# A change to a kernel

A Trainium2 kernel in raw Bass. Each change is traced through the code before it is run; then its result is given, and at the end why.

## The inputs

The reference program's inputs, by name, type and shape:

~~~text
x: float32 [1250, 768]
src: int32 [41250]
dst: int32 [41250]
L0_gnn_Wsrc: float32 [2, 768, 768]
L0_gnn_bsrc: float32 [2, 768]
L0_gnn_Wdst: float32 [2, 768, 768]
L0_gnn_bdst: float32 [2, 768]
L0_gnn_attn: float32 [2, 8, 96]
L0_gnn_ln_w: float32 [2, 768]
L0_gnn_ln_b: float32 [2, 768]
L0_gnn_on_w: float32 [768]
L0_gnn_on_b: float32 [768]
L0_mix_W_qkv: float32 [768, 2304]
L0_mix_b_qkv: float32 [2304]
L0_mix_W_out: float32 [768, 768]
L0_mix_b_out: float32 [768]
L0_ffn_in_weight: float32 [384, 768]
L0_ffn_in_bias: float32 [384]
L0_ffn_out_weight: float32 [384, 768]
~~~

## The kernel

This version passes the check below. Parts that the changes do not touch are left out, as marked.

~~~python
from contextlib import ExitStack, contextmanager
import concourse.bass as bass
from concourse import mybir
F32, BF16, I32 = mybir.dt.float32, mybir.dt.bfloat16, mybir.dt.int32
ALU, ACT, AX = mybir.AluOpType, mybir.ActivationFunctionType, mybir.AxisListType
P = 128
N, D, E = 1250, 768, 41250
LAYERS, H = 2, 8
HD = D // H
NT = -(-N // P)
FULL = N // P
LAST = N - FULL * P
KC = D // P
HALF = D // 2
# ... lines 15 to 23 left out
TILE_BITS = 7
UNROLL = 4
S = 32
QS = P // S
QS_BITS = 2
NS = NT * QS
TILES = (E + NS * (P - 1)) // P
NM = -(-TILES // G)
COLS = -(-NM * G // P)
SLOTS = COLS * P
# ... lines 34 to 36 left out
THIRD, THIRD_BITS = 171, 9
BANK = 512
# ... lines 39 to 44 left out
PAIRS = D // P
HID = 384
HC = HID // P
# ... lines 48 to 51 left out
    def __init__(self, engine, sem, at=0):
        self.engine, self.sem, self.at = engine, sem, at
    def __call__(self, instruction):
        self.at = self.at + 1
# ... lines 56 to 58 left out
    def sb(name, shape, dtype=F32):
        return ctx.enter_context(nc.sbuf_tensor(name, shape, dtype))
    return sb
@contextmanager
def signals(nc, names):
    with ExitStack() as ctx:
        sems = [ctx.enter_context(nc.semaphore(name)) for name in names]
        yield sems
        with nc.Block() as block:
            @block.sync
            def _(sp):
                for s in sems:
                    sp.sem_clear(s)
# ... lines 72 to 77 left out
def over(ap, n):
    return ap.unsqueeze(1).broadcast_to([ap.shape[0], n, ap.shape[1]])
# ... lines 80 to 82 left out
    def __init__(self, sb, name, sems, count=NT):
        self.count = count
        self.stats = sb(name + "_stats", [P, 2 * count, 6])
        self.mean = sb(name + "_mean", [P, count])
        self.dev = sb(name + "_dev", [P, count, 4])
        self.var = sb(name + "_var", [P, count])
        self.rstd = sb(name + "_rstd", [P, count])
        self.work = sb(name + "_work", [P, count])
        self.stats_done, self.order, self.applied = sems
# ... lines 92 to 237 left out
def stretches():
    out = []
    for j in range(G):
        at = j * NM
        while at < (j + 1) * NM:
            n = min((j + 1) * NM, (at // P + 1) * P) - at
# ... lines 244 to 250 stand in the diff
        return nc.dram_tensor(name, shape, dtype).ap()
    return dict(
        nc=nc,
        ident=sb("ident", [P, P]),
        iota_p=sb("iota_p", [P, 1]),
        node_of=sb("node_of", [P, 1]),
        split_of=sb("split_of", [P, 1]),
        iota_row=sb("iota_row", [P, P]),
        nodes=sb("nodes", [P, NT, D]),
# ... lines 260 to 263 left out
        src_index=sb("src_index", [P, NM + UNROLL, G], I32),
# ... lines 265 to 276 left out
        global_rows=dram("global_rows", [2 + SLOTS * P]),
        block_list=dram("block_list", [SLOTS], I32),
        table=dram("table", [NT * P, TX]),
        x_mix=dram("x_mix", [P, NT * D]),
        late_mixed=dram("late_mixed", [P, KC * LATE * P]),
# ... lines 282 to 289 left out
JOINED, ALONE = ((0, 1), (2, 3)), (4, 5)
# ... lines 291 to 294 left out
def places_of(nc, engine, places, m, macros, count=NS):
# ... lines 296 to 302 left out
def attend_signals(nc):
    return [nc.alloc_semaphore("at_" + s) for s in (*AT_SIGNALS, *(f"{s}{b}" for s in ("local_loaded", "flags_loaded", "gathered") for b in range(UNROLL)))]
class Ahead:
    def __init__(self, nc, sb):
        self.room = sb("ah_room", [P, 2 * G * TX])
        self.w_src, self.w_loaded = self.room[:, 0:KC * D].rearrange("p (c n) -> p c n", c=KC), nc.alloc_semaphore("ah_w_loaded")
        self.rows = [self.room[:, b * G * TX:(b + 1) * G * TX].rearrange("p (j x) -> p j x", j=G) for b in range(2)]
        self.place = [sb(f"ah_place{b}", [SP_ROWS, ME], BF16) for b in range(2)]
        self.index = [sb(f"ah_index{b}", [P, G], I32) for b in range(UNROLL)]
        self.attn_rows, self.attn_size, self.attn_sign = sb("ah_attn_rows", [KC, P]), sb("ah_attn_size", [P, KC]), sb("ah_attn_sign", [P, KC])
        self.cont_b, self.ends = sb("ah_cont_b", [P, 1], BF16), sb("ah_ends", [P, 2])
        self.pair_sign, self.sign_mask = sb("ah_pair_sign", [P, KC]), sb("ah_sign_mask", [P, KC, H])
def attend(layer, ahead, sums, table, local_rows, run_flags, src_index, dst_local, first_dst, still_first, block_of, sum_of,
           iota_row, split_of, ident, head_rows, quarter_mask, dst_rows, sems, nc, **_):
    with ExitStack() as ctx:
        def sb(name, shape, dtype=F32):
            return ctx.enter_context(nc.sbuf_tensor(f"{name}_{layer}", shape, dtype))
# ... lines 320 to 640 left out
PARTS = ((0, 1), (1, 2), (3, 3), (6, 4))
W_KV = 2 * D
# ... lines 643 to 649 stand in the diff
        w = [sb(f"mx_w{s}", [P, KC, D]) for s in range(2)]
# ... lines 651 to 656 left out
        here, after, falls = sb("mx_here", [EP, ER]), sb("mx_after", [EP, ER]), sb("mx_falls", [EP, ER])
        count, ones = sb("mx_count", [EP, 1]), sb("mx_ones", [EP, P])
        below = sb("mx_below", [EP, NS])
        shift = sb("mx_shift", [P, NT])
        turned = first_ps[:].rearrange("p b n -> p (b n)")
        key_ps = ctx.enter_context(nc.psum_tensor("mx_key_ps", [P, 2, BANK], F32))
        value_ps = ctx.enter_context(nc.psum_tensor("mx_value_ps", [P, 2, BANK], F32))
        kv_ps = ctx.enter_context(nc.psum_tensor("mx_kv_ps", [P, 2, BANK], F32))
        falls_ps = kv_ps[:, 0, BANK - 1:BANK]
        (kv_bias_loaded, made, pad_zero, zeros_made, masked, pairs_loaded, padded, counted, summed, checked, stats_done, scaled, node_ready,
         turned_done, turned_copied, key_done, key_taken, low_ready, exp_done, value_done, value_taken, kv_in, kv_done, kv_taken, order,
         cleared) = keep(["mx_" + s for s in (
             "kv_bias_loaded", "made", "pad_zero", "zeros_made", "masked", "pairs_loaded", "padded", "counted", "summed", "checked", "stats_done",
             "scaled", "node_ready", "turned_done", "turned_copied", "key_done", "key_taken", "low_ready", "exp_done", "value_done",
             "value_taken", "kv_in", "kv_done", "kv_taken", "order", "cleared")])
# ... lines 672 to 677 stand in the diff
            def _(sp):
                def load_x(g):
                    first, last = PARTS[g][0], min(sum(PARTS[g]), FULL)
# ... lines 681 to 724 left out
                def copy_turned(t):
                    act.wait_ge(turned_done, t + 1)
                    act.activation(nodes_t[:, :, t * P:(t + 1) * P], turned[:, 0:D].rearrange("p (c n) -> p c n", c=KC), ACT.Copy).then_inc(turned_copied, 1)
# ... lines 728 to 752 left out
            def _(pe):
# ... lines 754 to 770 left out
                def keys_by_values(t):
# ... lines 772 to 776 left out
                    for pair in range(PAIRS):
                        at = pair % 3 * (P + 1)
                        last = pe.matmul(kv_ps[:, pair // 3, at:at + P + 1], key_phi[t % 2][:, pair * P:(pair + 1) * P],
                                         value[t % 2][:, pair, :], start=True, stop=True)
                    last.then_inc(kv_done, 1)
# ... lines 782 to 787 stand in the diff
                        turn(t + 1)
                    product(t, 1, value_ps, value_taken, value_done)
                    if t:
                        keys_by_values(t - 1)
# ... lines 792 to 800 stand in the diff
            @block.vector
            def _(dve):
# ... lines 803 to 821 left out
                def make_masks():
# ... lines 823 to 825 left out
                    dve.tensor_reduce(quarter_mask[:, 0].rearrange("p (j a) -> p j a", j=QS), quarters, AX.X, ALU.add).then_inc(masked, 1)
                    dve.tensor_reduce(head_of[:], quarters.rearrange("p j a m -> p m j a"), AX.XY, ALU.add).then_inc(masked, 1)
                    dve.wait_ge(masked, 3)
# ... lines 829 to 834 stand in the diff
# ... lines 835 to 878 left out
                for t in range(1, NT):
# ... lines 880 to 884 left out
                    if t == 3:
                        turn_bias(dve)
                    if t > 2:
# ... lines 888 to 900 stand in the diff
        total = [room[:, b * D:(b + 1) * D] for b in range(ROWS)]
        pair_kv, pair_sum = sb("mx_pair_kv", [P, PAIRS, P]), sb("mx_pair_sum", [P, PAIRS, P])
# ... lines 903 to 916 stand in the diff
        local_b = sb("ix_local_b", [P, COLS, P], BF16)
        around = sb("ix_around", [P, COLS, P + 2])
        ones_b = sb("ix_ones_b", [1, P], BF16)
        row, same, near, diff = (sb("ix_" + s, [1, NM, G]) for s in ("row", "same", "near", "diff"))
# ... lines 921 to 925 left out
        zeroed, pair_ready, weighed, out_taken, q_order = keep(["mx2_" + s for s in (
            "zeroed", "pair_ready", "weighed", "out_taken", "order")])
        CH = len(CUTS)
# ... lines 929 to 942 stand in the diff
# ... lines 943 to 945 left out
# ... lines 946 to 963 stand in the diff
                sp.wait_ge(lists_made, 4)
                for j, m, c, at, n in stretches():
                    sp.dma_start(run_flags[m:m + n, j, :], runs[at:at + n, c].rearrange("p k e -> p (k e)")).then_inc(listed, 16)
                sp.wait_ge(listed, 2 * 16 * len(stretches()))
            @block.gpsimd
            def _(pool):
                pool.memset(pair_kv[:], 0.0).then_inc(zeroed, 1)
# ... lines 971 to 977 stand in the diff
                                                bass.IndirectOffsetOnAxis(base_i[:, c:c + 1], 0)).then_inc(gathered, 16)
# ... lines 979 to 999 left out
            def _(pe):
                def tile(t, between=None):
                    pe.wait_ge(out_taken, STEPS - CH + ((t + 1) * P - 1) // CUT + 1)
                    if t > 1:
                        pe.wait_ge(summed_up, t - 1)
                    for half in range(2):
                        if half and between:
                            between()
                        for c in range(KC):
                            last = pe.matmul(out_ps[t % 2][:, half, 0:HALF], mixed_t[:, c, t * P:(t + 1) * P], w_out[:, c, half * HALF:(half + 1) * HALF],
                                             start=c == 0, stop=c == KC - 1)
                    last.then_inc(done, 1)
# ... lines 1012 to 1038 left out
                def send_nodes():
                    pe.wait_ge(cols_ready, 3)
                    pe.matmul(ps[:, 0, 0:NM * G], ones_b[:], dst_local[0:1].rearrange("p m j -> p (m j)"), start=True, stop=True).then_inc(summed, 1)
                def send_firsts():
# ... lines 1043 to 1051 stand in the diff
                    tile(t)
            @block.vector
            def _(dve):
# ... lines 1055 to 1062 left out
                def add_tile(t):
                    dve.wait_ge(x_loaded[t % ROWS], 16 * (t // ROWS + 1))
                    row = total[t % ROWS]
                    step(dve.tensor_tensor(row, row, out_bias[:], ALU.add))
# ... lines 1067 to 1115 stand in the diff
                    step(dve.tensor_reduce(end[:], share[:], AX.X, ALU.add))
                    step(dve.tensor_scalar(end[:], end[:], start[:, 1:2], None, ALU.add))
                    step(dve.tensor_tensor(valid[:], end[:], base[:], ALU.subtract))
                    step(dve.tensor_scalar(shift[:], blk[:], float(-S), 1.0, ALU.mult, ALU.add))
                    step(dve.tensor_tensor(mask[:], over(iota_row[:, 0:P], COLS), valid[:].unsqueeze(2).broadcast_to([P, COLS, P]), ALU.is_lt))
# ... lines 1121 to 1160 left out
                def spread_firsts():
                    dve.wait_ge(summed, 1 + 2 * COLS)
# ... lines 1163 to 1169 stand in the diff
                    dve.tensor_copy(pair_kv[own, :, a:a + MIX_D], kv[own, :, a:a + MIX_D]).then_inc(pair_ready, 1)
# ... lines 1171 to 1190 stand in the diff
                for t in range(EARLY, NT):
# ... lines 1192 to 1195 left out
def mix(keep, ahead, sums, Wsrc, x, src, dst, W_qkv, b_qkv, W_out, b_out, on_b, k):
    nc = k["nc"]
    with ExitStack() as ctx:
        sb = allocator(nc, ctx)
        nodes_t = turned_nodes(sums)
        kv = sb("mx_kv", [P, PAIRS, P + 1])
        wq, q_bias = [sb(f"mx_wq{b}", [P, KC, P]) for b in range(2)], sb("mx_q_bias", [P, PAIRS])
        first_ps = ctx.enter_context(nc.psum_tensor("mx_first_ps", [P, 2, BANK], F32))
        room = sb("mx_room", [P, 6 * BANK])
        low, query = ([room[:, (2 * k + b) * BANK:(2 * k + b + 1) * BANK] for b in range(2)] for k in range(2))
        minus_bias, plus_bias = sb("mx_minus_bias", [P, PAIRS]), sb("mx_plus_bias", [P, PAIRS])
        *wq_loaded, q_bias_loaded, out_loaded = keep(["mx_wq_loaded0", "mx_wq_loaded1", "mx_q_bias_loaded", "mx_out_loaded"])
        bias_turned, q_done, q_low, q_exp, q_ready = keep(["mx2_" + s for s in ("bias_turned", "q_done", "q_low", "q_exp", "q_ready")])
# ... lines 1209 to 1219 left out
        def query_exp(act, k):
# ... lines 1221 to 1226 left out
            act.activation(low[k % 2][:, 0:size], low[k % 2][:, 0:size], ACT.Exp, scale=-1.0).then_inc(q_exp, 1)
        def take_query(dve, k):
            f, size = k // len(CUTS), CUTS[k % len(CUTS)][1]
# ... lines 1230 to 1237 stand in the diff
        out_loads = (
# ... lines 1239 to 1245 stand in the diff
        self.exponent, self.order, self.rooted = sb(name + "_exponent", [P, kinds * max(n for _, n in parts)]), nc.alloc_semaphore(name + "_order"), nc.alloc_semaphore(name + "_rooted")
        self.parts, self.kinds, self.width = parts, kinds, max(n for _, n in parts)
        self.total, self.centre = (sb(f"{name}_{s}", [P, kinds * NT]) for s in ("total", "centre"))
        shape = [P, len(parts) + kinds - 1, kinds * self.width]
        self.spread, self.rstd = sb(name + "_spread", shape), sb(name + "_rstd", shape)
        self.var = sb(name + "_var", shape[0:1] + shape[2:])
# ... lines 1252 to 1254 left out
        for g, (first, n) in enumerate(self.parts):
# ... lines 1256 to 1259 left out
        return next(g for g, (first, n) in enumerate(self.parts) if first <= t < first + n)
# ... lines 1261 to 1268 left out
    def ready(self, engine, t, kind=0):
        engine.wait_ge(self.rooted, self.part_of(t) * self.kinds + kind + 1)
    def scales(self, step, part, kind=0):
# ... lines 1272 to 1278 left out
    def __init__(self, nc, sb, psum, name, layer, sums, nodes, ident, ln_w, ln_b, norms, spare_ps=None, spared=0):
        self.spare_ps, self.spared = spare_ps, spared
        self.norms, self.parts = norms, norms.parts
        self.layer, self.sums, self.nodes, self.ident, self.ln_w, self.ln_b = layer, sums, nodes, ident, ln_w, ln_b
        self.gain, self.offset = sb(name + "_gain", [P, D]), sb(name + "_offset", [P, D])
# ... lines 1284 to 1296 left out
    def move(self, pe, t):
        if t >= (2 if self.spare_ps is not None and t < self.spared else 1):
            pe.wait_ge(self.averaged, t - 1 if self.spare_ps is not None and t < self.spared else t)
        for k in range(HH):
            for m in range(HM):
                for q in range(QS):
                    last = pe.matmul(self.target(t)[q * S:(q + 1) * S, k, m * HW:(m + 1) * HW], self.ident[:, m * S:(m + 1) * S],
                                     self.sums[:, q * NT + t, k * HW:(k + 1) * HW], start=True, stop=True)
        last.then_inc(self.moved, 1)
# ... lines 1306 to 1361 left out
        sb = allocator(nc, ctx)
        name = f"pr{layer}"
        room = sums[:].rearrange("p s d -> p (s d)")[:, 0:KC * D]
        w_src, bias = ahead.w_src, [sb(f"{name}_b{s}", [P, D]) for s in range(2)]
# ... lines 1366 to 1383 left out
        settle = Settle(nc, sb, moved_ps, f"se{layer}", layer - 1, sums, nodes, ident, ln_w, ln_b, RowNorms(nc, sb, name + "_norms", TURN_PARTS, 1), ps[1], 3) if layer else None
# ... lines 1385 to 1474 left out
                def copy_turned(i):
                    act.wait_ge(turned_done, i + 1)
                    act.activation(buffer(i), turned[:, 0:D].rearrange("p (q c n) -> p q c n", q=2, n=P), ACT.Copy).then_inc(node_t_ready, 1)
# ... lines 1478 to 1648 left out
LAST_PARTS = tuple((t, 2) for t in range(0, NT, 2))
AHEAD = 6
def finish(on_w, in_weight, in_bias, out_weight, W_out, out, ln_w, ln_b, sums, nc, ident, nodes, x_mix, late_mixed, **_):
    with ExitStack() as ctx:
        sb = allocator(nc, ctx)
        gain = sb("fi_gain", [P, D])
        y = sb("fi_y", [P, NT, D])
# ... lines 1656 to 1662 stand in the diff
        node_t = [sb(f"fi_node_t{b}", [P, KC, P]) for b in range(2)]
        hidden = [sb(f"fi_hidden{b}", [P, HC, P]) for b in range(2)]
        turned = ctx.enter_context(nc.psum_tensor("fi_turned", [P, 2 * BANK], F32))
        hidden_ps = [ctx.enter_context(nc.psum_tensor(f"fi_hidden_ps{b}", [P, BANK], F32)) for b in range(2)]
        out_ps = ctx.enter_context(nc.psum_tensor("fi_out_ps", [P, 2, BANK], F32))
        moved_ps = ctx.enter_context(nc.psum_tensor("fi_moved_ps", [P, 2, BANK], F32))
        (gain_loaded, w_in_loaded, w_out_loaded, w_turned, w_ready, order, h_centred, h_squared, h_shrunk, summed_up, y_centred, y_squared, scaled,
         node_ready, turned_done, node_t_ready, hidden_done, hidden_ready, out_done, added, stored) = ctx.enter_context(signals(nc, ["fi_" + s for s in (
             "gain_loaded", "w_in_loaded", "w_out_loaded", "w_turned", "w_ready", "order", "h_centred", "h_squared", "h_shrunk", "summed_up",
# ... lines 1672 to 1679 stand in the diff
        SETTLED, SUMMED, SCALED = range(3)
        LAST_OF = len(LAST_PARTS) - 1
        def tiles(part):
            return range(2 * part, 2 * part + 2) if 0 <= part < len(LAST_PARTS) else ()
        with nc.Block() as block:
# ... lines 1685 to 1699 left out
            def _(sp):
                def load_y(g):
                    sp.dma_start(y[:, 2 * g:2 * g + 2, :], x_mix.rearrange("p (t d) -> p t d", t=NT)[:, 2 * g:2 * g + 2, :]).then_inc(y_loaded[g], 16)
                def load_late_w(half):
                    at = slice(half * HALF, (half + 1) * HALF)
                    sp.dma_start(late_w[:, :, at], W_out[:, at].rearrange("(c p) n -> p c n", p=P)).then_inc(late_w_loaded[half], 16)
# ... lines 1706 to 1718 stand in the diff
                    sp.wait_ge(added, 2 * t + 2)
                    sp.dma_start(out[t * P:t * P + n, :], y[0:n, t, :]).then_inc(stored, 16)
                sp.wait_ge(stored, 16 * NT)
            @block.scalar
            def _(act):
# ... lines 1724 to 1738 left out
                def copy_turned(t):
                    act.wait_ge(turned_done, t + 1)
                    if t > 1:
                        act.wait_ge(hidden_done, t - 1)
                    act.activation(node_t[t % 2][:], turned[:, 0:D].rearrange("p (c n) -> p c n", c=KC), ACT.Copy).then_inc(node_t_ready, 1)
                def gelu(t):
# ... lines 1745 to 1747 left out
                    for c in range(HC):
                        act.activation(hidden[t % 2][:, c, :], hidden_ps[t % 2][:, c * P:(c + 1) * P], ACT.Gelu, bias=bias[:, c:c + 1]).then_inc(hidden_ready, 1)
# ... lines 1750 to 1758 stand in the diff
                settle.square(act, 1)
                settle.bend(act, 2)
                turn_weight(0)
# ... lines 1762 to 1774 stand in the diff
                        for t in now:
# ... lines 1776 to 1779 left out
                            act.wait_ge(w_out_loaded, 32)
# ... lines 1781 to 1795 stand in the diff
            def _(pe):
# ... lines 1797 to 1823 left out
                def turn_weights(c):
                    if c:
                        pe.wait_ge(w_ready, c)
                    else:
                        pe.wait_ge(w_in_loaded, 16)
# ... lines 1829 to 1843 stand in the diff
                    if AHEAD <= t < NT:
# ... lines 1845 to 1858 stand in the diff
                    turn_node(one)
# ... lines 1860 to 1870 stand in the diff
# ... lines 1871 to 1873 left out
            def _(dve):
# ... lines 1875 to 1898 left out
                def close(t):
                    settle.shrink(dve, t)
# ... lines 1901 to 1910 stand in the diff
# ... lines 1911 to 1916 left out
                for part in range(len(LAST_PARTS)):
# ... lines 1918 to 1923 stand in the diff
                        take(t)
# ... lines 1925 to 1931 left out
                    for t in coming:
# ... lines 1933 to 1940 stand in the diff
def program(nc, x, src, dst, Wsrc, bsrc, Wdst, bdst, attn, ln_w, ln_b, on_w, on_b, W_qkv, b_qkv, W_out, b_out,
# ... lines 1942 to 1977 left out
~~~

## The check

Each version is built for the chip and then run in the instruction-level simulator with its race detector on. The run must end, and the outputs must be finite and agree with the reference within bounds. A version can fail by a data race, a semaphore race, a deadlock, NaN or inf, wrong values, a read of memory that it has not written, or a refusal by the build. The simulator fills memory that was never written with NaN and refuses most reads of bytes that still belong to an earlier tile.

## Change 1, to the kernel above

~~~diff
--- before.py
+++ after.py
@@ -244,7 +244,7 @@
             out.append((j, at - j * NM, at // P, at % P, n))
             at += n
     return out
-LATE = 2
+LATE = 1
 EARLY = NT - LATE
 def persistent(nc, sb):
     def dram(name, shape, dtype=F32):
@@ -643,7 +643,57 @@
 CUT = -(-NT * P // 3)
 CUTS = [(at, min(CUT, NT * P - at)) for at in range(0, NT * P, CUT)]
 assert CUT <= BANK
-def load_and_mix(keep, start, first_ps, turn_bias, query_products, query_exp, take_query, bias_turned, x, src, dst, W_qkv, b_qkv, nodes_t, kv, wq, q_bias, wq_loaded, q_bias_loaded, nc, nodes, ident, iota_p, node_of, iota_row,
+class TileLists:
+    def __init__(self, keep, sb):
+        self.start, self.first = sb("mx_start", [P, NS + 1]), sb("ix_first", [P, NS + 1])
+        self.size, self.size_i, self.none = sb("ix_size", [P, NS]), sb("ix_size_i", [P, NS], I32), sb("ix_none", [P, NS])
+        self.tile_no, self.step_to = sb("ix_tile_no", [P, COLS]), sb("ix_step", [P, NS - 1])
+        self.passed, self.share = sb("ix_passed", [P, COLS, NS - 1]), sb("ix_share", [P, COLS, NS - 1])
+        self.split_i, self.quarter = sb("ix_split_i", [P, 1], I32), sb("ix_quarter", [P, COLS], I32)
+        self.blk, self.blk_i, self.shift = sb("ix_blk", [P, COLS]), sb("ix_blk_i", [P, COLS], I32), sb("ix_shift", [P, COLS])
+        self.base, self.base_i = sb("ix_base", [P, COLS]), sb("ix_base_i", [P, COLS], I32)
+        self.base_made, self.lists_made = keep(["ix_base_made", "ix_lists_made"])
+    def prepare(self, step, iota_p, iota_row, split_of):
+        dve = step.engine
+        step(dve.memset(self.none[:], 0.0))
+        step(dve.memset(self.start[:, 0:1], 0.0))
+        step(dve.memset(self.first[:, 0:1], 0.0))
+        step(dve.tensor_scalar(self.tile_no[:], iota_row[:, 0:COLS], float(P), iota_p[:], ALU.mult, ALU.add))
+        step(dve.tensor_scalar(split_of[:], iota_p[:], float(THIRD), None, ALU.mult))
+        step(dve.tensor_copy(self.split_i[:], split_of[:]))
+        step(dve.tensor_scalar(self.split_i[:], self.split_i[:], THIRD_BITS, None, ALU.arith_shift_right))
+        step(dve.tensor_copy(split_of[:], self.split_i[:]))
+    def list_tiles(self, step):
+        dve = step.engine
+        start, first, size, size_i, none, tile_no, step_to = self.start, self.first, self.size, self.size_i, self.none, self.tile_no, self.step_to
+        passed, share, base, base_i, shift, blk, blk_i, quarter = (
+            self.passed, self.share, self.base, self.base_i, self.shift, self.blk, self.blk_i, self.quarter)
+        step(dve.tensor_tensor(size[:], start[:, 1:], start[:, 0:NS], ALU.subtract))
+        step(dve.tensor_scalar(size[:], size[:], float(P - 1), None, ALU.add))
+        step(dve.tensor_copy(size_i[:], size[:]))
+        step(dve.tensor_scalar(size_i[:], size_i[:], TILE_BITS, None, ALU.arith_shift_right))
+        step(dve.tensor_copy(size[:], size_i[:]))
+        step(dve.tensor_tensor_scan(first[:, 1:], none[:], size[:], 0.0, ALU.add, ALU.add))
+        step(dve.tensor_tensor(passed[:], over(first[:, 1:NS], COLS), tile_no[:].unsqueeze(2).broadcast_to([P, COLS, NS - 1]), ALU.is_le))
+        step(dve.tensor_tensor(step_to[:], first[:, 1:NS], first[:, 0:NS - 1], ALU.subtract))
+        step(dve.tensor_scalar(step_to[:], step_to[:], float(-P), None, ALU.mult))
+        step(dve.tensor_tensor(step_to[:], step_to[:], start[:, 1:NS], ALU.add))
+        step(dve.tensor_tensor(step_to[:], step_to[:], start[:, 0:NS - 1], ALU.subtract))
+        step(dve.tensor_tensor(share[:], passed[:], over(step_to[:], COLS), ALU.mult))
+        step(dve.tensor_reduce(base[:], share[:], AX.X, ALU.add))
+        step(dve.tensor_scalar(shift[:], tile_no[:], float(P), None, ALU.mult))
+        step(dve.tensor_tensor(base[:], base[:], shift[:], ALU.add))
+        step(dve.tensor_scalar(base[:], base[:], float(E), None, ALU.min))
+        step(dve.tensor_copy(base_i[:], base[:]))
+        dve.sem_inc(self.base_made, 1)
+        step(dve.tensor_reduce(blk[:], passed[:], AX.X, ALU.add))
+        step(dve.tensor_copy(blk_i[:], blk[:]))
+        step(dve.tensor_scalar(quarter[:], blk_i[:], QS - 1, None, ALU.bitwise_and))
+        step(dve.tensor_scalar(blk_i[:], blk_i[:], QS_BITS, None, ALU.arith_shift_right))
+        step(dve.tensor_scalar(quarter[:], quarter[:], NT, None, ALU.mult))
+        step(dve.tensor_tensor(blk_i[:], blk_i[:], quarter[:], ALU.add))
+        dve.sem_inc(self.lists_made, 1)
+def load_and_mix(keep, lists, first_ps, turn_bias, query_products, query_exp, take_query, bias_turned, x, src, dst, W_qkv, b_qkv, nodes_t, kv, wq, q_bias, wq_loaded, q_bias_loaded, nc, nodes, ident, iota_p, node_of, split_of, iota_row,
                  row_valid, head_mask, head_rows, quarter_mask, src_pad, dst_pad, unsorted, **_):
     with ExitStack() as ctx:
         sb = allocator(nc, ctx)
@@ -672,6 +722,7 @@
         x_loaded = keep([f"mx_x_loaded{g}" for g in range(len(PARTS))])
         w_loaded = [keep([f"mx_w_loaded{s}{half}" for half in range(2)]) for s in range(2)]
         blocks_counted, blocks_summed = keep(["mx_blocks_counted", "mx_blocks_summed"])
+        blocks_ps = kv_ps[:, 1, BANK - NS:BANK]
         norms = [Norm(sb, f"mx_norm{g}", (stats_done, order, None), n) for g, (_, n) in enumerate(PARTS)]
         with nc.Block() as block:
             @block.sync
@@ -782,6 +833,9 @@
                 pe.wait_ge(made, 4)
                 turn(0)
                 for t in range(NT):
+                    if t == FULL:
+                        pe.wait_ge(blocks_counted, 1)
+                        pe.matmul(blocks_ps, ones[:], below[:], start=True, stop=True).then_inc(blocks_summed, 1)
                     pe.wait_ge(turned_copied, t + 1)
                     product(t, 0, key_ps, key_taken, key_done)
                     if t + 1 < NT:
@@ -792,9 +846,6 @@
                     else:
                         pe.wait_ge(counted, 1)
                         pe.matmul(falls_ps, ones[:], count[:], start=True, stop=True).then_inc(summed, 1)
-                pe.wait_ge(key_taken, NT)
-                pe.wait_ge(blocks_counted, 1)
-                pe.matmul(key_ps[:, 0, 0:NS], ones[:], below[:], start=True, stop=True).then_inc(blocks_summed, 1)
                 query_products(pe, 0)
                 keys_by_values(NT - 1)
                 query_products(pe, 1)
@@ -829,6 +880,7 @@
                     dve.tensor_scalar(quarter_mask[:, 1], quarter_mask[:, 0], -1.0, None, ALU.mult).then_inc(masked, 1)
                     dve.tensor_copy(head_rows[:].rearrange("p (m d) -> p m d", m=HM), head_of[:].unsqueeze(2).broadcast_to([P, HM, S])).then_inc(masked, 1)
                     dve.wait_ge(masked, 5)
+                    dve.wait_ge(made, 6 + QS)
                 def count_blocks(blocks):
                     for b in blocks:
                         step(dve.tensor_scalar(falls[:], here[:], float((b + 1) * S), None, ALU.is_lt, ALU.add, accum_out=below[:, b:b + 1]))
@@ -888,13 +940,16 @@
                         count_blocks(range((t - 3) * 8, min((t - 2) * 8, NS)))
                     if t == 2 + NS // 8:
                         dve.sem_inc(blocks_counted, 1)
+                        lists.prepare(step, iota_p, iota_row, split_of)
+                    if t == FULL - 1:
+                        dve.wait_ge(blocks_summed, 1)
+                        step(dve.tensor_copy(lists.start[:, 1:], blocks_ps))
+                        lists.list_tiles(step)
                 dve.wait_ge(bias_turned, 2)
-                dve.wait_ge(blocks_summed, 1)
-                step(dve.tensor_copy(start[:, 1:], key_ps[:, 0, 0:NS]))
                 take_query(dve, 0)
                 add_kv(NT - 1)
 ROWS = 4
-def mix_queries_out_and_index(keep, start, first_ps, room, query, query_products, query_exp, take_query, q_done, q_ready, ahead, Wsrc, W_qkv, kv, wq, wq_loaded, out_loads, x, dst, w_out, out_bias, offset, out_loaded, mixed_t, x_mix, late_mixed, nc, ident, iota_p, node_of, split_of, iota_row, src_index,
+def mix_queries_out_and_index(keep, lists, first_ps, room, query, query_products, query_exp, take_query, q_done, q_ready, ahead, Wsrc, W_qkv, kv, wq, wq_loaded, out_loads, x, dst, w_out, out_bias, offset, out_loaded, mixed_t, x_mix, late_mixed, nc, ident, iota_p, node_of, split_of, iota_row, src_index,
                       dst_local, first_dst, still_first, block_of, sum_of, src_pad, dst_pad, local_rows, global_rows, run_flags, block_list, **_):
     with ExitStack() as ctx:
         sb = allocator(nc, ctx)
@@ -903,14 +958,9 @@
         den = sb("mx_den", [P, BANK])
         before = sb("ix_before", [1, 1])
         ones = sb("ix_ones", [1, P])
-        first = sb("ix_first", [P, NS + 1])
-        split_i = sb("ix_split_i", [P, 1], I32)
-        size, size_i, none = sb("ix_size", [P, NS]), sb("ix_size_i", [P, NS], I32), sb("ix_none", [P, NS])
-        tile_no, step_to = sb("ix_tile_no", [P, COLS]), sb("ix_step", [P, NS - 1])
-        passed, share = sb("ix_passed", [P, COLS, NS - 1]), sb("ix_share", [P, COLS, NS - 1])
-        quarter = sb("ix_quarter", [P, COLS], I32)
-        blk, blk_i, shift = sb("ix_blk", [P, COLS]), sb("ix_blk_i", [P, COLS], I32), sb("ix_shift", [P, COLS])
-        base, base_i, valid, end = sb("ix_base", [P, COLS]), sb("ix_base_i", [P, COLS], I32), sb("ix_valid", [P, COLS]), sb("ix_end", [P, COLS])
+        valid, end = sb("ix_valid", [P, COLS]), sb("ix_end", [P, COLS])
+        start, step_to, passed, share, shift = lists.start, lists.step_to, lists.passed, lists.share, lists.shift
+        blk, blk_i, base, base_i, base_made, lists_made = lists.blk, lists.blk_i, lists.base, lists.base_i, lists.base_made, lists.lists_made
         rows_i, rows = (wq[b][:].rearrange("p c n -> p (c n)")[:, 0:COLS * 2 * P].rearrange("p (c k n) -> p c k n", c=COLS, k=2) for b in range(2))
         rows_i = rows_i.bitcast(I32)
         mask, glob, local = sb("ix_mask", [P, COLS, P]), sb("ix_glob", [P, COLS, P]), sb("ix_local", [P, COLS, P])
@@ -929,14 +979,18 @@
         STEPS = PAIRS * CH
         done, summed_up = keep(["mx3_" + s for s in ("done", "summed_up")])
         x_loaded, kept = (keep([f"mx3_{s}{b}" for b in range(ROWS)]) for s in ("x_loaded", "kept"))
-        (order, before_made, summed, base_made, lists_made, stored, listed,
+        (order, before_made, summed, stored, listed,
          cols_ready, around_loaded, blocks_loaded, based, late_kept) = keep(["ix_" + s for s in (
-             "order", "before_made", "summed", "base_made",
-             "lists_made", "stored", "listed", "cols_ready", "around_loaded", "blocks_loaded", "based", "late_kept")])
+             "order", "before_made", "summed", "stored", "listed", "cols_ready", "around_loaded", "blocks_loaded", "based", "late_kept")])
         gathered = nc.alloc_semaphore("ix_gathered")
         with nc.Block() as block:
             @block.sync
             def _(sp):
+                sp.wait_ge(before_made, 1)
+                for at in (0, 1 + SLOTS * P):
+                    sp.dma_start(global_rows[at:at + 1].rearrange("(o e) -> o e", o=1), before[:]).then_inc(stored, 16)
+                sp.wait_ge(lists_made, 1)
+                sp.dma_start(block_list.rearrange("(c p) -> p c", c=COLS), blk_i[:], allow_slow_non_contiguous=True).then_inc(stored, 16)
                 for f in range(2, PAIRS):
                     sp.wait_ge(q_done, (f - 1) * CH)
                     sp.dma_start(wq[f % 2][:], W_qkv[:, f * P:(f + 1) * P].rearrange("(c p) n -> p c n", p=P)).then_inc(wq_loaded[f % 2], 16)
@@ -946,18 +1000,13 @@
                 sp.wait_ge(weighed, STEPS)
                 for t in range(ROWS):
                     sp.dma_start(total[t], x[t * P:(t + 1) * P, :]).then_inc(x_loaded[t], 16)
-                sp.dma_start(ahead.w_src, Wsrc[0].rearrange("(c p) n -> p c n", p=P)).then_inc(ahead.w_loaded, 16)
-                sp.wait_ge(before_made, 1)
-                for at in (0, 1 + SLOTS * P):
-                    sp.dma_start(global_rows[at:at + 1].rearrange("(o e) -> o e", o=1), before[:]).then_inc(stored, 16)
-                sp.wait_ge(lists_made, 1)
-                sp.dma_start(block_list.rearrange("(c p) -> p c", c=COLS), blk_i[:], allow_slow_non_contiguous=True).then_inc(stored, 16)
                 sp.wait_ge(lists_made, 2)
                 sp.dma_start(global_rows[1:1 + SLOTS * P].rearrange("(c p e) -> p c e", c=COLS, p=P), glob[:]).then_inc(stored, 16)
                 sp.wait_ge(stored, 64)
                 sp.dma_start(around[:], bass.AP(global_rows.tensor, 0, [[P, P], [P * P, COLS], [1, P + 2]])).then_inc(around_loaded, 16)
                 sp.dma_start(block_of[:].rearrange("o (m j) -> o m j", j=G), block_list[0:G * NM].rearrange("(o j m) -> o m j", o=1, j=G),
                              allow_slow_non_contiguous=True).then_inc(blocks_loaded, 16)
+                sp.dma_start(ahead.w_src, Wsrc[0].rearrange("(c p) n -> p c n", p=P)).then_inc(ahead.w_loaded, 16)
                 sp.wait_ge(lists_made, 3)
                 for j, m, c, at, n in stretches():
                     sp.dma_start(local_rows[m:m + n, j, :], local_b[at:at + n, c, :]).then_inc(listed, 16)
@@ -971,7 +1020,7 @@
                 pool.memset(pair_sum[:], 0.0).then_inc(zeroed, 1)
                 pool.memset(before[:], -2.0).then_inc(before_made, 1)
                 pool.wait_ge(base_made, 1)
-                pool.wait_ge(q_done, STEPS)
+                pool.wait_ge(q_done, (PAIRS - 1) * CH)
                 for c in range(COLS):
                     for k, pad in enumerate((src_pad, dst_pad)):
                         pool.indirect_dma_start(rows_i[:, c, k, :], None, pad.rearrange("(e o) -> e o", o=1),
@@ -1043,9 +1092,9 @@
                     pe.wait_ge(cols_ready, 4)
                     for j in range(G):
                         pe.matmul(ps[j * S:(j + 1) * S, 1, 0:NM], ones[0:1, 0:S], near[:, :, j], start=True, stop=True).then_inc(summed, 1)
-                for t in range(1, 3):
-                    tile(t)
+                tile(1)
                 turn_lists()
+                tile(2)
                 tile(3, send_nodes)
                 tile(4, send_firsts)
                 for t in range(5, EARLY):
@@ -1067,49 +1116,12 @@
                     dve.wait_ge(done, t + 1)
                     halves = row.rearrange("p (s d) -> p s d", s=2)
                     dve.tensor_tensor(halves, out_ps[t % 2][:, :, 0:HALF], halves, ALU.add).then_inc(summed_up, 1)
-                def prepare():
-                    step(dve.memset(ones[:], 1.0))
-                    step(dve.memset(ones_b[:], 1.0))
-                    step(dve.memset(none[:], 0.0))
-                    step(dve.memset(start[:, 0:1], 0.0))
-                    step(dve.memset(first[:, 0:1], 0.0))
-                    step(dve.tensor_scalar(tile_no[:], iota_row[:, 0:COLS], float(P), iota_p[:], ALU.mult, ALU.add))
-                    step(dve.tensor_scalar(split_of[:], iota_p[:], float(THIRD), None, ALU.mult))
-                    step(dve.tensor_copy(split_i[:], split_of[:]))
-                    step(dve.tensor_scalar(split_i[:], split_i[:], THIRD_BITS, None, ALU.arith_shift_right))
-                    step(dve.tensor_copy(split_of[:], split_i[:]))
                 def base_tile(t):
                     dve.wait_ge(x_loaded[t % ROWS], 16 * (t // ROWS + 1))
                     dve.tensor_tensor(total[t % ROWS], total[t % ROWS], out_bias[:], ALU.add).then_inc(based, 1)
                 def join_bias():
                     dve.wait_ge(out_loaded, 48)
                     step(dve.tensor_tensor(out_bias[:], out_bias[:], offset[:], ALU.add))
-                def list_tiles():
-                    step(dve.tensor_tensor(size[:], start[:, 1:], start[:, 0:NS], ALU.subtract))
-                    step(dve.tensor_scalar(size[:], size[:], float(P - 1), None, ALU.add))
-                    step(dve.tensor_copy(size_i[:], size[:]))
-                    step(dve.tensor_scalar(size_i[:], size_i[:], TILE_BITS, None, ALU.arith_shift_right))
-                    step(dve.tensor_copy(size[:], size_i[:]))
-                    step(dve.tensor_tensor_scan(first[:, 1:], none[:], size[:], 0.0, ALU.add, ALU.add))
-                    step(dve.tensor_tensor(passed[:], over(first[:, 1:NS], COLS), tile_no[:].unsqueeze(2).broadcast_to([P, COLS, NS - 1]), ALU.is_le))
-                    step(dve.tensor_tensor(step_to[:], first[:, 1:NS], first[:, 0:NS - 1], ALU.subtract))
-                    step(dve.tensor_scalar(step_to[:], step_to[:], float(-P), None, ALU.mult))
-                    step(dve.tensor_tensor(step_to[:], step_to[:], start[:, 1:NS], ALU.add))
-                    step(dve.tensor_tensor(step_to[:], step_to[:], start[:, 0:NS - 1], ALU.subtract))
-                    step(dve.tensor_tensor(share[:], passed[:], over(step_to[:], COLS), ALU.mult))
-                    step(dve.tensor_reduce(base[:], share[:], AX.X, ALU.add))
-                    step(dve.tensor_scalar(shift[:], tile_no[:], float(P), None, ALU.mult))
-                    step(dve.tensor_tensor(base[:], base[:], shift[:], ALU.add))
-                    step(dve.tensor_scalar(base[:], base[:], float(E), None, ALU.min))
-                    step(dve.tensor_copy(base_i[:], base[:]))
-                    dve.sem_inc(base_made, 1)
-                    step(dve.tensor_reduce(blk[:], passed[:], AX.X, ALU.add))
-                    step(dve.tensor_copy(blk_i[:], blk[:]))
-                    step(dve.tensor_scalar(quarter[:], blk_i[:], QS - 1, None, ALU.bitwise_and))
-                    step(dve.tensor_scalar(blk_i[:], blk_i[:], QS_BITS, None, ALU.arith_shift_right))
-                    step(dve.tensor_scalar(quarter[:], quarter[:], NT, None, ALU.mult))
-                    step(dve.tensor_tensor(blk_i[:], blk_i[:], quarter[:], ALU.add))
-                    dve.sem_inc(lists_made, 1)
                 def bound_tiles():
                     step(dve.tensor_tensor(step_to[:], start[:, 2:], start[:, 1:NS], ALU.subtract))
                     step(dve.tensor_tensor(share[:], passed[:], over(step_to[:], COLS), ALU.mult))
@@ -1163,7 +1175,8 @@
                     step(dve.tensor_scalar(first_dst[:], ps[:, 0, 0:NM * G], node_of[:], -1.0, ALU.is_equal, ALU.mult))
                     dve.wait_ge(summed, 1 + 2 * COLS + G)
                     step(dve.tensor_copy(still_first[:], ps[:, 1, 0:NM]))
-                prepare()
+                step(dve.memset(ones[:], 1.0))
+                step(dve.memset(ones_b[:], 1.0))
                 dve.wait_ge(zeroed, 2)
                 for a in range(0, P, MIX_D):
                     own = slice(a, a + MIX_D)
@@ -1171,20 +1184,19 @@
                     dve.tensor_copy(pair_sum[own, :, a:a + MIX_D], kv[own, :, P:P + 1].broadcast_to([MIX_D, PAIRS, MIX_D])).then_inc(pair_ready, 1)
                 for k in range(1, STEPS):
                     take_query(dve, k)
+                    if k == 1:
+                        bound_tiles()
                     divide(k - 1)
                 divide(STEPS - 1)
+                list_rows()
                 join_bias()
-                list_tiles()
-                bound_tiles()
                 add_tile(0)
-                list_rows()
                 add_tile(1)
-                add_tile(2)
                 copy_columns()
                 flag_runs()
                 compare_firsts()
-                add_tile(3)
-                add_tile(4)
+                for t in range(2, 5):
+                    add_tile(t)
                 spread_firsts()
                 for t in range(5, EARLY - 1):
                     add_tile(t)
@@ -1230,8 +1242,8 @@
             dve.wait_ge(q_exp, k + 1)
             dve.scalar_tensor_tensor(query[k % 2][:, 0:size], first_ps[:, k % 2, 0:size], plus_bias[:, f:f + 1], low[k % 2][:, 0:size],
                                      ALU.add, ALU.max).then_inc(q_ready, 1)
-        start = sb("mx_start", [P, NS + 1])
-        load_and_mix(keep, start, first_ps, turn_bias, query_products, query_exp, take_query, bias_turned, x, src, dst, W_qkv, b_qkv, nodes_t, kv, wq, q_bias, wq_loaded, q_bias_loaded, **k)
+        lists = TileLists(keep, sb)
+        load_and_mix(keep, lists, first_ps, turn_bias, query_products, query_exp, take_query, bias_turned, x, src, dst, W_qkv, b_qkv, nodes_t, kv, wq, q_bias, wq_loaded, q_bias_loaded, **k)
         sort_edges(src, dst, **k)
         mixed_t = sb("mx_mixed_t", [P, PAIRS, NT * P])
         w_out, out_bias, offset = sb("mx_wo", [P, KC, D]), sb("mx_bo", [P, D]), sb("mx_offset", [P, D])
@@ -1239,7 +1251,7 @@
             (w_out[:], W_out.rearrange("(c p) n -> p c n", p=P), out_loaded),
             (out_bias[:], b_out.rearrange("(o n) -> o n", o=1).broadcast_to([P, D]), out_loaded),
             (offset[:], on_b.rearrange("(o n) -> o n", o=1).broadcast_to([P, D]), out_loaded))
-        mix_queries_out_and_index(keep, start, first_ps, room, query, query_products, query_exp, take_query, q_done, q_ready, ahead, Wsrc, W_qkv, kv, wq, wq_loaded, out_loads, x, dst,
+        mix_queries_out_and_index(keep, lists, first_ps, room, query, query_products, query_exp, take_query, q_done, q_ready, ahead, Wsrc, W_qkv, kv, wq, wq_loaded, out_loads, x, dst,
                                   w_out, out_bias, offset, out_loaded, mixed_t, **k)
 class RowNorms:
     def __init__(self, nc, sb, name, parts, kinds):
@@ -1656,7 +1668,7 @@
         w_in_rows = sb("fi_w_in_rows", [P, HC, D])
         w_in = sb("fi_w_in", [P, KC, HID])
         w_out = sb("fi_w_out", [P, HC, D])
-        late_w, late_t, late = sb("fi_late_w", [P, KC, D]), sb("fi_late_t", [P, KC, LATE * P]), sb("fi_late", [P, LATE, D])
+        late_w, late_t = sb("fi_late_w", [P, KC, D]), sb("fi_late_t", [P, KC, P])
         bias = sb("fi_bias", [P, HC])
         shift = sb("fi_shift", [P, NT])
         junk = [sb(f"fi_junk{b}", [P, D]) for b in range(2)]
@@ -1672,8 +1684,8 @@
              "y_centred", "y_squared", "scaled", "node_ready", "turned_done", "node_t_ready", "hidden_done", "hidden_ready", "out_done", "added",
              "stored")]))
         y_loaded = ctx.enter_context(signals(nc, [f"fi_y_loaded{g}" for g in range(len(LAST_PARTS))]))
-        late_t_loaded, late_w_loaded0, late_w_loaded1, late_done, late_copied, late_added = ctx.enter_context(signals(nc, ["fi_" + s for s in (
-            "late_t_loaded", "late_w_loaded0", "late_w_loaded1", "late_done", "late_copied", "late_added")]))
+        late_t_loaded, late_w_loaded0, late_w_loaded1, late_done, late_added = ctx.enter_context(signals(nc, ["fi_" + s for s in (
+            "late_t_loaded", "late_w_loaded0", "late_w_loaded1", "late_done", "late_added")]))
         late_w_loaded = late_w_loaded0, late_w_loaded1
         norms = RowNorms(nc, sb, "fi_norms", LAST_PARTS, 3)
         settle = Settle(nc, sb, moved_ps, "se", LAYERS - 1, sums, nodes, ident, ln_w, ln_b, norms, out_ps, AHEAD)
@@ -1706,13 +1718,14 @@
                 settle.load(sp)
                 sp.dma_start(w_in_rows[:], in_weight.rearrange("(c p) n -> p c n", p=P)).then_inc(w_in_loaded, 16)
                 sp.dma_start(late_t[:], late_mixed.rearrange("p (c n) -> p c n", c=KC)).then_inc(late_t_loaded, 16)
-                load_late_w(0)
                 sp.dma_start(gain[:], on_w.rearrange("(o n) -> o n", o=1).broadcast_to([P, D])).then_inc(gain_loaded, 16)
                 load_y(0)
+                load_late_w(0)
                 load_late_w(1)
+                load_y(LAST_OF)
                 sp.dma_start(w_out[:], out_weight.rearrange("(c p) n -> p c n", p=P)).then_inc(w_out_loaded, 16)
                 sp.dma_start(bias[:], in_bias.rearrange("(c p) -> p c", p=P), allow_slow_non_contiguous=True).then_inc(w_out_loaded, 16)
-                for g in range(1, len(LAST_PARTS)):
+                for g in range(1, LAST_OF):
                     load_y(g)
                 for t in range(NT):
                     n = P if t < FULL else LAST
@@ -1750,9 +1763,6 @@
                 def turn_weight(c):
                     act.wait_ge(w_turned, c + 1)
                     act.activation(w_in[:, :, c * P:(c + 1) * P], turned[:, 0:D].rearrange("p (c n) -> p c n", c=KC), ACT.Copy).then_inc(w_ready, 1)
-                def copy_late(half, n):
-                    act.wait_ge(late_done, half * LATE + n + 1)
-                    act.activation(late[:, n, half * HALF:(half + 1) * HALF], hidden_ps[n][:, 0:HALF], ACT.Copy).then_inc(late_copied, 1)
                 settle.bend(act, 0)
                 settle.bend(act, 1)
                 settle.square(act, 0)
@@ -1762,13 +1772,13 @@
                 square_h(0)
                 turn_weight(1)
                 square_h(1)
-                copy_late(0, 0)
                 settle.bend(act, 3)
                 turn_weight(2)
                 for part in range(len(LAST_PARTS) + 1):
                     done, now, coming = (tiles(part + k) for k in (-1, 0, 1))
                     if part:
-                        copy_turned(done[0])
+                        if part > 1:
+                            copy_turned(done[0])
                         for t in coming[0:1]:
                             settle.bend(act, t)
                         copy_turned(done[1])
@@ -1781,15 +1791,12 @@
                         gelu(done[0])
                     for t in now:
                         square_y(t)
-                    if part == 0:
-                        copy_late(0, 1)
                     if part:
                         gelu(done[1])
                     for t in now:
                         normalize(t)
                     if part == 0:
-                        copy_late(1, 0)
-                        copy_late(1, 1)
+                        copy_turned(now[0])
                     for t in coming:
                         settle.square(act, t)
             @block.tensor
@@ -1829,15 +1836,12 @@
                     for n in range(KC):
                         last = pe.transpose(turned[:, n * P:(n + 1) * P], w_in_rows[:, c, n * P:(n + 1) * P], ident[:])
                     last.then_inc(w_turned, 1)
-                def late_product(half, n):
-                    if half:
-                        pe.wait_ge(late_copied, n + 1)
-                    else:
+                def late_product(half):
+                    if half == 0:
                         pe.wait_ge(late_t_loaded, 16)
-                    if n == 0:
-                        pe.wait_ge(late_w_loaded[half], 16)
+                    pe.wait_ge(late_w_loaded[half], 16)
                     for c in range(KC):
-                        last = pe.matmul(hidden_ps[n][:, 0:HALF], late_t[:, c, n * P:(n + 1) * P], late_w[:, c, half * HALF:(half + 1) * HALF],
+                        last = pe.matmul(hidden_ps[half][:, 0:HALF], late_t[:, c, :], late_w[:, c, half * HALF:(half + 1) * HALF],
                                          start=c == 0, stop=c == KC - 1)
                     last.then_inc(late_done, 1)
                 def move(t):
@@ -1845,14 +1849,11 @@
                         settle.move(pe, t)
                 for t in range(4):
                     settle.move(pe, t)
-                turn_weights(0)
-                late_product(0, 0)
-                turn_weights(1)
-                late_product(0, 1)
-                turn_weights(2)
+                for c in range(HC):
+                    turn_weights(c)
                 settle.move(pe, 4)
-                late_product(1, 0)
-                settle.move(pe, 5)
+                late_product(0)
+                late_product(1)
                 pe.wait_ge(w_ready, HC)
                 for part in range(len(LAST_PARTS)):
                     one, two = tiles(part)
@@ -1860,11 +1861,12 @@
                     if part:
                         put_out(one - 1)
                     else:
-                        late_product(1, 1)
+                        settle.move(pe, 5)
                         pe.wait_ge(w_out_loaded, 32)
-                        pe.wait_ge(late_copied, 2 * LATE)
                     turn_node(two)
                     move(one + 5)
+                    if part == 0:
+                        pe.wait_ge(late_added, 2)
                     hide(one)
                     hide(two)
                     move(one + 6)
@@ -1901,10 +1903,11 @@
                     settle.close(dve, t, norms.total_of(t, SUMMED))
                     centre_h(t)
                 def add_late():
-                    dve.wait_ge(late_copied, 2 * LATE)
                     dve.wait_ge(y_loaded[LAST_OF], 16)
-                    dve.tensor_tensor(y[:, EARLY:, :], y[:, EARLY:, :], late[:], ALU.add).then_inc(late_added, 1)
-                    dve.wait_ge(late_added, 1)
+                    for half in range(2):
+                        row = y[:, EARLY, half * HALF:(half + 1) * HALF]
+                        dve.wait_ge(late_done, half + 1)
+                        dve.tensor_tensor(row, hidden_ps[half][:, 0:HALF], row, ALU.add).then_inc(late_added, 1)
                 def sum_rows(t):
                     shrink_h(t)
                     sum_up(t)
@@ -1918,6 +1921,10 @@
                     before, done, now, coming = (tiles(part + k) for k in (-2, -1, 0, 1))
                     for t in coming[0:1]:
                         take(t)
+                    if part == 1:
+                        add_late()
+                    if part == LAST_OF:
+                        dve.wait_ge(late_added, 2)
                     for t in now:
                         close(t)
                     for t in coming[1:2]:
@@ -1933,8 +1940,6 @@
                         settle.add(dve, t)
                     for t in done[0:1]:
                         add(t)
-                    if part == 2:
-                        add_late()
                 add(NT - 3)
                 add(NT - 2)
                 add(NT - 1)
~~~

### Trace

1. The hunks in order.
 - `LATE` 2→1, so `EARLY` = 9.
 - `TileLists` gathers the index tensors and `base_made`, `lists_made`, with `prepare` and `list_tiles`.
 - `blocks_ps = kv_ps[:, 1, BANK - NS:BANK]`.
 - PE issues the blocks matmul at `t == FULL` instead of after the loop, and the `key_taken` wait is removed.
 - `make_masks` gains `dve.wait_ge(made, 6 + QS)`.
 - DVE runs `prepare` at t = 7, and copies `blocks_ps` and runs `list_tiles` at t = 8.
 - Second phase: SP stores of `before` and `block_list` move first, and the `w_src` load moves later. The Pool wait becomes `(PAIRS - 1) * CH`. `turn_lists`, `bound_tiles`, `list_rows` and `add_tile` are reordered.
 - `finish`: `late` and `late_copied` go, DVE adds `hidden_ps` straight into `y`, and the loads, `settle.move(5)` and `copy_turned` move.

2. Sizes. N = 1250 gives NT = 10, FULL = 9, NS = 40, and TILES = (41250 + 40*127)//128 = 361. `kv_ps` is [P, 2, 512] fp32, so each index of its middle dimension is one 2 KiB bank. `blocks_ps` is columns 472..511 of the second bank. `keys_by_values` writes `at:at + P + 1` with `at` up to 258, so columns 0..386 of both banks. The bytes are disjoint. All these matmuls use start and stop together, so clearing the bank's bits harms no partial sum.

3. Does the new DVE wait at t = 8 deadlock? PE reaches the blocks matmul after its trip t = 8: `product(8, 0)`, `turn(9)`, `product(8, 1)`, `keys_by_values(7)`. `blocks_counted` comes from DVE trip 2 + 40//8 = 7. After the DVE loop only `add_kv(NT - 1)` remains, and the loop starts at 1, which indicates `add_kv(t - 1)` in the trip. Its lines are left out, but the tail of the trip is printed without it, so it stands before the `blocks_summed` wait. At trip 8, `add_kv(7)` needs `kv_done` from PE trip 8, which is the last work before the blocks matmul. Once that has come, only `blocks_counted` stands before the matmul, so no cycle shows.

4. What keeps the blocks matmul off its bank while DVE reads it? PE trip 8 ends with `last.then_inc(kv_done, 1)` for tile 7. Trip 9 starts with `pe.wait_ge(blocks_counted, 1)`, met since DVE trip 7, then `pe.matmul(blocks_ps, ...)`. Between them stands no `kv_taken` wait. The same `kv_done` value 8 releases DVE's `add_kv(7)`, which has to take pairs 3..5 out of bank 1. PE writes columns 472..511 of bank 1 on all 128 partitions while DVE may read columns 0..386. The PSUM page of the Trainium skill says that two different engines on one bank and quadrant collide even at disjoint columns. The removed form waited for `key_taken` before using its bank.

5. Could a DVE instruction order that pair the other way? The DVE wait on `blocks_summed` follows `add_kv(7)`, so it orders only the later copy. An earlier trip cannot help, since tile 7's sums do not exist before `kv_done` = 8. This pair stays open on the printed lines.

6. The next PE write, `keys_by_values(8)`, also uses bank 1, against the DVE copy of `blocks_ps`. Its waits are in lines 772 to 776, left out, so whether a signal issued after the copy stands in them cannot be settled.

7. Who writes the list inputs? `prepare` zeroes `none`, `start[:, 0:1]` and `first[:, 0:1]`, and makes `tile_no` and `split_of`. The copy fills `start[:, 1:]` before `list_tiles`. The new `made` wait precedes `prepare`, whose inputs are `iota_row` and `iota_p`. The increments of `made` are hidden. `list_tiles` is otherwise the same sequence under `step`.

8. Does the earlier Pool gather overwrite live weights? With CH = 3, `q_done` 15 means f = 0..4 are finished. `rows_i` is `wq[0]`, last used by f = 4, while f = 5 uses `wq[1]`. The gather writes only `rows_i`. That closes on the parity. SP's `stored` count is still 2 + 1 + 1 DMAs, or 64.

9. The tile order. PE `tile(2)` needs `summed_up` 1 and `tile(3)` needs 2, both given by `add_tile(0)` and `add_tile(1)` before `copy_columns`. `tile(4)` needs 3, from `add_tile(2)` after `compare_firsts`, and `send_firsts` follows `cols_ready` 4. `spread_firsts` stays after `add_tile(4)`. No printed wait points backwards. `bound_tiles` at k = 1 uses `start` and `passed`, complete since the first phase.

10. `finish`. `late_mixed` holds KC*1*P columns and `late_t` is [P, KC, P], so the shapes agree. Each half of 384 columns has its own `hidden_ps`. DVE waits `late_done` 1 then 2 and increments `late_added` to 2, which PE awaits before `hide(0)`. Does DVE reach part 1 in time? `take(4)` needs the move of tile 4, issued before the late products; PE also issues moves 0..5 and both turns before its wait. `y_loaded[LAST_OF]` is still issued exactly once. DVE takes one PSUM input with `y` in SBUF, which is legal. The halves are disjoint, and `late_added` is awaited again at `LAST_OF`, so this part closes as far as printed.

11. The weighing. The index move and the late product close on printed lines. Open is the PE write into bank 1 of `kv_ps` beside `add_kv(7)`: both start from the end of `keys_by_values(7)` and nothing visible separates them. The doubt is that the bytes are disjoint and the matmul is short, and that `add_kv` itself is hidden. The forecast is a PSUM bank conflict found as a race, held with moderate confidence.

Verdict before the run: it fails with a data race (chance of passing: 45 in 100).

### Result

The version failed with a data race.

~~~text
PsumBankConflict: PSUM bank conflict (core 0): DVE READ(mx_kv_ps) and the earlier PE WRITE(mx_kv_ps) both use PSUM bank 7, partitions 0-31, and nothing orders them: the earlier instruction is PE instruction #326 and engine DVE is only synchronized with PE instructions through #325.
Prior Instruction I-550 :  PE Matmult wait:S[mx_blocks_counted]>=1 out=[dt.float32@mx_kv_ps_set+984:[[1024, 128], [1, 40]]] in=[dt.float32@mx_below_set:[[40, 125], [1, 40]], dt.float32@mx_ones_set:[[128, 125], [1, 128]]] start_tensor_calc=True stop_tensor_calc=True tile_size=(128, 128) tile_position=(0, 0)  update:S[mx_blocks_summed]++1
Current Instruction I-1116 : DVE TensorTensor wait:S[mx_kv_done]>=8 out=[dt.float32@mx_kv_set:[[774, 128], [1, 774]]] in=[dt.float32@mx_kv_ps_set:[[1024, 128], [512, 2], [1, 387]], dt.float32@mx_kv_set:[[774, 128], [1, 774]]] op=AluOpType.add  update:S[mx_order]++1
~~~

## Trying a fix

Steps 4 and 5 found it: PE #326, `mx_kv_ps` offset 984 (512 + 472), against DVE I-1116, which waits `mx_kv_done` >= 8. `blocks_counted` must follow that read. The bank needs guarding against step 6's write too, so a second count follows the copy.

~~~diff
--- before.py
+++ after.py
@@ -843,4 +843,6 @@
                     product(t, 1, value_ps, value_taken, value_done)
                     if t:
+                        if t == FULL:
+                            pe.wait_ge(blocks_counted, 2)
                         keys_by_values(t - 1)
                     else:
@@ -940,9 +942,10 @@
                         count_blocks(range((t - 3) * 8, min((t - 2) * 8, NS)))
                     if t == 2 + NS // 8:
-                        dve.sem_inc(blocks_counted, 1)
                         lists.prepare(step, iota_p, iota_row, split_of)
                     if t == FULL - 1:
+                        dve.sem_inc(blocks_counted, 1)
                         dve.wait_ge(blocks_summed, 1)
                         step(dve.tensor_copy(lists.start[:, 1:], blocks_ps))
+                        dve.sem_inc(blocks_counted, 1)
                         lists.list_tiles(step)
                 dve.wait_ge(bias_turned, 2)
~~~

The first count now follows `add_kv(7)`, so the blocks matmul starts after that read. The second follows the copy and holds back `keys_by_values(8)`. The second increment comes after `blocks_summed`, hence after PE's first wait. A deadlock would need DVE trip 8 to depend, before a count, on PE work behind PE's wait for that count, which is unlikely. Faults in the later phases that this one hid weigh more, since part of their waits is left out. Chance of passing: 68 in 100.

The patched version passed the check.

The run confirms that the patched order has no conflict and no deadlock; it was not run on a chip. The patch cures the fault: the blocks matmul waits until DVE has taken tile 7. PE's trip 9, which that matmul opens, now waits for the same count. Whether the second count is needed rests on left-out lines 772 to 776, and no run tested it alone. That `add_kv(7)` stands before the first count follows from the message: at I-1116 DVE had not yet passed its wait on `blocks_summed`, or it would be synchronized with PE through #326, and the patch puts the count directly before that wait. That the standalone `sem_inc` comes after the end of the read, and not only after its dispatch, rests on the wait in the class behind `step`, whose lines 56 to 58 are left out.

## Why change 1 failed

The deciding rule is the PSUM page's: two engines must not be in one bank and quadrant at once, and the check enforces it. The increment that releases DVE's add comes from the PE instruction just before the blocks matmul, so it orders DVE with what PE did before and with nothing after. The old kernel put the sums in `key_ps`, a bank outside `kv_ps`, behind `key_taken` >= NT.

On a chip, not run, the same page reports `PSUM_COLLISION` with wrong reads when such accesses overlap, so the harm is real.

The trace in hindsight. Step 4 decided it: it named the pair that the message shows. Step 5 rightly held that no earlier DVE wait helps.
Step 3 is false in "After the DVE loop only `add_kv(NT - 1)` remains": a wait on `bias_turned` and `take_query(dve, 0)` also follow. Its placing of `add_kv` before the `blocks_summed` wait rested on left-out lines, and the message bears it out.
Step 6, on left-out lines 772 to 776, stays unsettled for the failing version; in the patched version PE's wait for `blocks_counted` >= 2 orders that write after the copy. The passing run shows no deadlock of the kind step 3 asked about.

To carry over. When an engine's result is moved into spare columns of a PSUM bank, check that every other engine's access to that bank and quadrant is ordered with it: an increment made before the new write, such as `kv_done` here, orders nothing after it.
